# Token convolution, normalisation, self-attention and low-band feed-forward over eight batches

A Trainium2 kernel in raw Bass, and a series of changes to it. Each change is traced through the code, then its result is given.

Each of eight batches passes through a five-tap convolution with ReLU, a batch normalisation, a residual self-attention with layer norms, and a GELU feed-forward on a pairwise-averaged band whose change is added back. PE does all matrix products and transposes into PSUM; the scalar and vector engines evacuate PSUM, normalise and split values into high and low parts; Pool adds residuals and makes low parts; the sync queue loads and stores. The attention blocks overlap neighbouring batches, with double buffers indexed by batch parity such as `h[u]`, `z[u]`, `g[u]` and `o[u]`. The feed-forward tail chains `hidden`, `gelu`, `split_g`, `project`, `band_change`, `spread` and `finish` for each batch. Ordering across engines, and much of it within one engine, is by counting semaphores that the code raises with `then_inc` and awaits with `wait_ge`.

## The inputs

The reference program's inputs, by name, type and shape:

~~~text
x: float32 [8, 750, 80]
L0_tok_W: float32 [128, 400]
L0_tok_b: float32 [128]
L0_tok_gamma: float32 [128]
L0_tok_beta: float32 [128]
L0_ffn_fc1_w: float32 [512, 128]
L0_ffn_fc1_b: float32 [512]
L0_ffn_fc2_w: float32 [64, 512]
L0_ffn_fc2_b: float32 [64]
~~~

## The kernel

This version passes the check below. Parts that the changes do not touch are left out, as marked.

~~~python
import concourse.bass as bass
from concourse import mybir
from contextlib import ExitStack
FP32 = mybir.dt.float32
F32R = mybir.dt.float32r
FP16 = mybir.dt.float16
ALU = mybir.AluOpType
ACT = mybir.ActivationFunctionType
B, L, D = 8, 750, 80
TAPS = 5
C = 128
HID = 512
T = L - (TAPS - 1)
NP = T // 2
P = 128
EPS = 1e-5
NB = -(-NP // P)
NT = 2 * NB
ROWS = [min(P, NP - P * j) for j in range(NB)]
NPE = NP + 1
TPAD = NP + P * NB
ZW = 2 * NPE + P
PF = 2 * D
PB = PF - P
SPAN = 3
NPX = L // 2
XROWS = [min(P, NPX - P * j) for j in range(NB)]
XW = P + SPAN * PB
WPAD = D + P + SPAN * PF
X_DMAS = 5
KC = HID // P
CH = C // 2
RSQRT_STEPS = 10
LN_STEPS = 5 + RSQRT_STEPS
WARM_START = 9
WARM_NORM, WARM_Z = 12, 18
SHIFT = -64.0
def tower_kernel(nc, x, tok_w, tok_b, tok_gamma, tok_beta, fc1_w, fc1_b, fc2_w, fc2_b, consts, out):
    ctx = ExitStack()
    with ctx:
        def sb(name, shape, dt=FP32):
            return ctx.enter_context(nc.sbuf_tensor(name, shape, dt))
        def ps(name, shape, dt=FP32):
            return ctx.enter_context(nc.psum_tensor(name, shape, dt))
        def sem(name):
            return ctx.enter_context(nc.semaphore(name))
        warm = sb("warm", [P, 512], FP16)
        cst = sb("cst", [P, 2 * P])
        interp2, dup = cst[:, 0:P], cst[:, P:2 * P]
# ... lines 50 to 176 left out
        o_mm = sem("o_mm")
        rden_ok, h2_ok, n_ok = sem("rden_ok"), sem("h2_ok"), sem("n_ok")
        q_ok, ll2_ok, ll_hi_ok, ll_lo_ok = sem("q_ok"), sem("ll2_ok"), sem("ll_hi_ok"), sem("ll_lo_ok")
        r_ok = sem("r_ok")
        ll_tr = sem("ll_tr")
        ll_t_ok = sem("ll_t_ok")
        f_mm = sem("f_mm")
        g_ok = sem("g_ok")
        g_hi_dve, g_hi_act = sem("g_hi_dve"), sem("g_hi_act")
        g_lo_dve, g_lo_pool = sem("g_lo_dve"), sem("g_lo_pool")
        u_mm, u_ok, d_mm, o_ok = sem("u_mm"), sem("u_ok"), sem("d_mm"), sem("o_ok")
        block = ctx.enter_context(nc.Block())
        x_v = x.rearrange("b (p two) d -> b p (two d)", two=2)
        out_v = out.rearrange("b (p two) c -> b p (two c)", two=2)
        FULL = P * (NB - 1)
        def tile_cols(i):
            return (i // NB) * NP + (i % NB) * P
        @block.sync
        def _(sp):
            def load_x(b, u):
                sp.dma_start(xin[u][:, 0:NB - 1, 0:PF], x_v[b, 0:FULL, :].rearrange("(j p) n -> p j n", p=P))\
                  .then_inc(x_in[u], 16)
                sp.dma_start(xin[u][0:XROWS[-1], NB - 1, 0:PF], x_v[b, FULL:NPX, :]).then_inc(x_in[u], 16)
                for s in range(1, SPAN):
                    sp.dma_start(xin[u][:, 0:NB - 1, P + s * PB:P + (s + 1) * PB],
                                 x_v[b, s:s + FULL, P:PF].rearrange("(j p) n -> p j n", p=P)).then_inc(x_in[u], 16)
                at = x_v[b, FULL + 1:FULL + 2, P:PF].offset
                sp.dma_start(xin[u][0:ROWS[-1], NB - 1, PF:XW].rearrange("p (s n) -> p s n", n=PB),
                             bass.AP(tensor=x.tensor, offset=at, ap=[[PF, ROWS[-1]], [PF, SPAN - 1], [1, PB]]))\
                  .then_inc(x_in[u], 16)
            load_x(0, 0)
            load_x(1, 1)
            sp.dma_start(bias_c[:, :], tok_b.rearrange("(p a) -> p a", a=1)).then_inc(bias_in, 16)
            sp.wait_ge(x_tr, 1)
            load_x(2, 0)
            sp.dma_start(cst[:, :], consts[:, 0:2 * P]).then_inc(cst_in, 16)
            sp.dma_start(fc1_rows[:, :, :], fc1_w.rearrange("(k p) c -> p k c", p=P)).then_inc(fc_in, 16)
            sp.dma_start(fc2_rows[:, :], fc2_w).then_inc(fc_in, 16)
            sp.wait_ge(x_tr, 2)
            load_x(3, 1)
            for col, src in ((gamma_c, tok_gamma), (beta_c, tok_beta)):
                sp.dma_start(col[:, :], src.rearrange("(p a) -> p a", a=1)).then_inc(col_in, 16)
            for k in range(KC):
                sp.dma_start(fc1_bias[:, k:k + 1], fc1_b[P * k:P * k + P].rearrange("(p a) -> p a", a=1))\
                  .then_inc(col_in, 16)
            sp.dma_start(fc2_bias[0:CH, :], fc2_b.rearrange("(p a) -> p a", a=1)).then_inc(col_in, 16)
            with sp.Fori(2, B // 2) as i:
                for u in range(2):
                    sp.wait_ge(x_tr, 2 * i + u - 1)
                    load_x(2 * i + u, u)
            def store(b, u, turn):
                sp.wait_ge(o_ok, b + 1)
                sp.dma_start(out_v[b, 0:FULL, :].rearrange("(j p) n -> p j n", p=P),
                             o[u][:, 0:NB - 1, :, :].rearrange("p j t c -> p j (t c)"))\
                  .then_inc(out_done[u], 16)
                sp.dma_start(out_v[b, FULL:NP, :],
                             o[u][0:ROWS[-1], NB - 1, :, :].rearrange("p t c -> p (t c)"))\
                  .then_inc(out_done[u], 16)
            with sp.Fori(0, B // 2) as i:
                for u in range(2):
                    store(2 * i + u, u, i)
            for u in range(2):
                sp.wait_ge(out_done[u], 32 * (B // 2))
        @block.gpsimd
        def _(pool):
            pool.memset(shift_c[:, :], SHIFT).then_inc(cleared, 1)
            pool.memset(wpad[:, 0:D], 0.0)
            pool.memset(wpad[:, D + TAPS * D:], 0.0).then_inc(cleared, 1)
            for u in range(2):
                pool.memset(xa_hi[u][:, NPX:NPX + 1].bitcast(FP32), 0.0)
                pool.memset(xa_lo[u][:, NPX:NPX + 1].bitcast(FP32), 0.0)
                pool.memset(xb_hi[u][:, NP:NPE].bitcast(FP32), 0.0)
                pool.memset(xb_lo[u][:, NP:NPE].bitcast(FP32), 0.0)
            pool.memset(y[:, B * T:], 0.0)
            pool.memset(zt_hi[:, 2 * NPE:], 0.0)
            pool.memset(zt_lo[:, 2 * NPE:], 0.0)
            pool.memset(e[:, :, T:], 1.0)
            pool.memset(u_sb[0][:, NPE:], 0.0)
            pool.memset(u_sb[1][:, NPE:], 0.0).then_inc(r_ok, 1)
            for u in range(2):
                pool.memset(z[u][:, :, C:C + 1], 1.0).then_inc(cleared, 1)
            pool.wait_ge(folded_ok, 1)
            pool.tensor_tensor(fc2_hl[:, :, 1, :], fc2_raw.rearrange("p (k c) -> p k c", c=CH),
                               fc2_hl[:, :, 0, :].bitcast(FP32), ALU.subtract)
            pool.tensor_tensor(fc1_lo[:, :], fc1_raw, fc1_hi[:, :].bitcast(FP32), ALU.subtract)\
                .then_inc(fold_ok, 1)
            def residual(b):
                pool.wait_ge(n_ok, b + 1)
                pool.tensor_tensor(r[:, b, :, :].rearrange("p t c -> p (t c)"),
                                   h2[:, :, :].rearrange("p t c -> p (t c)"),
                                   n[:, :, :].rearrange("p t c -> p (t c)"), ALU.add).then_inc(r_ok, 1)
            with pool.Fori(0, B - 1) as b:
                residual(b)
            def split_g(b, u):
                if not (isinstance(b, int) and b < 2):
                    pool.wait_ge(u_mm, b - 1)
                for k in range(KC - 1):
                    pool.wait_ge(g_hi_act, (KC - 1) * b + k + 1)
                    pool.tensor_tensor(g_lo[u][:, k, :], g[u][:, k, :],
                                       g_hi[u][:, k, :].bitcast(FP32), ALU.subtract).then_inc(g_lo_pool, 1)
            for b in range(B):
                split_g(b, b % 2)
                if b == 4:
                    residual(B - 1)
        @block.tensor
        def _(pe):
            def keep_warm(products):
                for _ in range(products):
                    nc.tensor.matmul(warm_ps, warm[:, 0:P], warm[:, :], start=True, stop=True)
            def transpose_w(par):
                off = D * (1 - par)
                for s in range(SPAN):
                    nc.tensor.transpose(wt_ps[:, par, s, :], wpad[:, off + PF * s:off + PF * s + P], ident)
                if par == 0:
                    pe.wait_ge(wb_ok, 1)
                nc.tensor.transpose(wt_ps[0:SPAN * PB, par, SPAN, :],
                                    wb[:, par, :, :].rearrange("p s n -> p (s n)"), ident).then_inc(wt_tr, 1)
            def transpose_x(b, u, turn):
                pe.wait_ge(x_in[u], 16 * X_DMAS * (turn + 1))
                if not (isinstance(b, int) and b == 0):
                    pe.wait_ge(x_lo_ok, b)
                for j in range(NB):
                    last = nc.tensor.transpose(xa_ps[:, P * j:P * j + XROWS[j]], xin[u][0:XROWS[j], j, 0:P],
                                               ident[0:XROWS[j], 0:XROWS[j]])
                if isinstance(b, int) and b == 0:
# ... lines 302 to 360 left out
            pe.wait_ge(fct_ok, 1)
            nc.tensor.matmul(fold_ps, interp2, fc1_t[:, :], start=True, stop=True).then_inc(fold_mm, 1)
            def start_attention():
                pe.wait_ge(y_ok, 2 * B)
                keep_warm(WARM_NORM)
                pe.wait_ge(x_lo_ok, B)
                for par in range(2):
                    if par == 0:
                        pe.wait_ge(h_ch_ok, 1)
                    else:
                        pe.wait_ge(h_ch_odd_ok, 1)
                    for j in range(NB):
                        at = par * NP + P * j
                        last = nc.tensor.transpose(h0_ps[:, par, j, :], h_ch[:, at:at + P], ident)
                    last.then_inc(h_even_tr if par == 0 else h_tr, 1)
                keep_warm(WARM_Z)
                pe.wait_ge(ident16_ok, 1)
                pe.wait_ge(h_ok, 1)
                pe.wait_ge(folded_ok, 1)
                for part, zs in enumerate((z_hi, z_lo)):
                    for par in range(2):
                        if part == 0:
                            pe.wait_ge(z_hi_ok if par == 0 else z_hi_odd_ok, 1)
                        else:
                            pe.wait_ge(z_lo_even_ok if par == 0 else z_lo_ok, 1)
                        for j in range(NB):
                            rows = min(P, NPE - P * j)
                            last = nc.tensor.transpose(zt0_ps[part][par][:, P * j:P * j + rows],
                                                       zs[0:rows, NB * par + j, :],
                                                       ident16[0:rows, 0:rows])
                        last.then_inc(z_even_tr if par == 0 else z_tr, 1)
            def transpose_h(b):
                pe.wait_ge(h_ch_ok, b + 1)
                pe.wait_ge(zt_hi_ok, b)
                pe.wait_ge(zt_lo_ok, b)
                if not (isinstance(b, int) and b == 1):
                    pe.wait_ge(ll_t_ok, b - 1)
                for i in range(NT):
                    at = tile_cols(i)
                    last = nc.tensor.transpose(h_ps[:, i, :], h_ch[:, at:at + P], ident)
                last.then_inc(h_tr, 1)
# ... lines 402 to 413 left out
            def transpose_ll(b, dst):
                pe.wait_ge(ll_lo_ok, b + 1)
                for j in range(NB):
                    rows = min(P, NPE - P * j)
                    last = nc.tensor.transpose(dst[:, P * j:P * j + rows],
                                               ll_hl[0:rows, j, :, :].rearrange("p a c -> p (a c)").bitcast(FP32),
                                               ident[0:rows, 0:rows])
                last.then_inc(ll_tr, 1)
# ... lines 422 to 432 left out
            def attend(b, zu, i):
                par, j = i // NB, i % NB
                if j == 0:
                    if isinstance(b, int) and b == 0:
                        pe.wait_ge(y_ok, 2 * B)
                    else:
                        pe.wait_ge(h2_ok, 2 * b - 1 + par)
                for k in range(NT):
                    if i == 0:
                        pe.wait_ge(e_ok, NT * b + k + 1)
                    rows = ROWS[k % NB]
                    last = nc.tensor.matmul(o_ps[:, par, j * (C + 1):(j + 1) * (C + 1)],
                                            e[0:rows, k, tile_cols(i):tile_cols(i) + P],
                                            z[zu][0:rows, k, :], start=(k == 0), stop=(k == NT - 1))
                if j == NB - 1:
                    last.then_inc(o_mm, 1)
            def hidden(b):
                pe.wait_ge(ll_t_ok, b + 2)
                for k in range(KC):
                    if isinstance(b, int) and b == 0:
                        pe.wait_ge(e_ok, B * NT)
                    else:
                        pe.wait_ge(g_ok, KC * b - (KC - 1) + k)
                    rhs = ll_t[:, b, :]
                    nc.tensor.matmul(f_ps[:, k, 0:NPE], fc1_hi[:, P * k:P * k + P], rhs, start=True, stop=False)
                    nc.tensor.matmul(f_ps[:, k, 0:NPE], fc1_lo[:, P * k:P * k + P], rhs, start=False, stop=True)\
                      .then_inc(f_mm, 1)
            def attention(b, u, first=False, last=False):
                pe.wait_ge(zt_hi_ok, b + 1)
                pe.wait_ge(zt_lo_ok, b + 1)
                scores(b, 0)
                scores(b, 1)
                if not last:
                    transpose_h(b + 1)
                for i in range(2, NT):
                    scores(b, i)
                attend(b, u, 0)
                attend(b, u, 1)
                if last:
                    pe.wait_ge(fold_ok, 1)
                    hidden(0)
                attend(b, u, 2)
                attend(b, u, 3)
                if last:
                    hidden(1)
                else:
                    pe.wait_ge(h_ok, b + 2)
                    transpose_z(b + 1)
                attend(b, u, 4)
                if not first:
                    if not last:
                        pe.wait_ge(zt_hi_ok, b + 2)
                    transpose_ll(b - 1, ll_ps)
                attend(b, u, 5)
            start_attention()
            attention(0, 0, first=True)
            with pe.Fori(0, B // 2 - 1) as i:
                attention(2 * i + 1, 1)
                attention(2 * i + 2, 0)
            attention(B - 1, 1, last=True)
            def project(b, u):
                if isinstance(b, int) and b < 2:
                    pe.wait_ge(ll_t_ok, B)
                else:
                    pe.wait_ge(u_ok, b - 1)
                for k in range(KC):
                    if k == KC - 1:
                        pe.wait_ge(g_hi_dve, b + 1)
                    else:
                        pe.wait_ge(g_hi_act, (KC - 1) * b + k + 1)
                    lhs = fc2_hl[:, k, :, :].rearrange("p a c -> p (a c)")
                    nc.tensor.matmul(u_ps[:, u, 0:NPE], lhs, g_hi[u][:, k, :], start=(k == 0), stop=False)
                    if k == KC - 1:
                        pe.wait_ge(g_lo_dve, b + 1)
                    else:
                        pe.wait_ge(g_lo_pool, (KC - 1) * b + k + 1)
                    last = nc.tensor.matmul(u_ps[:, u, 0:NPE], lhs, g_lo[u][:, k, :], start=False, stop=(k == KC - 1))
                last.then_inc(u_mm, 1)
            def spread(b, u):
                pe.wait_ge(u_ok, b + 1)
                if isinstance(b, int) and b == 0:
                    pe.wait_ge(h2_ok, 2 * B)
                elif b > 1:
                    pe.wait_ge(o_ok, b - 1)
                for j in range(NB):
                    last = nc.tensor.matmul(d_ps[:, u, C * j:C * j + C], u_sb[u][:, P * j:P * j + P], dup,
                                            start=True, stop=True)
                last.then_inc(d_mm, 1)
            hidden(2)
            project(0, 0)
            project(1, 1)
            hidden(3)
            spread(0, 0)
            project(2, 0)
            hidden(4)
            spread(1, 1)
            project(3, 1)
            spread(2, 0)
            hidden(5)
            project(4, 0)
            pe.wait_ge(o_ok, 2)
            transpose_ll(B - 1, ll_last_ps)
            hidden(6)
            pe.wait_ge(ll_t_ok, B + 1)
            spread(3, 1)
            project(5, 1)
            spread(4, 0)
            hidden(7)
            project(6, 0)
            spread(5, 1)
            project(7, 1)
            spread(6, 0)
            spread(7, 1)
        @block.scalar
        def _(act):
            act.dma_start(ident, consts[:, 2 * P:3 * P]).then_inc(ident_in, 16)
            act.dma_start(wpad[:, D:D + TAPS * D], tok_w).then_inc(w_in, 16)
            act.wait_ge(cleared, 1)
            nc.scalar.activation(bn_half[:, :], shift_c[:, :], ACT.Exp).then_inc(table_ok, 1)
            nc.scalar.activation(ln_off[:, 0:1], shift_c[:, :], ACT.Copy).then_inc(ll_t_ok, 1)
            def weights_hi(par):
                act.wait_ge(wt_tr, par + 1)
                nc.scalar.activation(w_hi[:, par, 0:SPAN, :], wt_ps[:, par, 0:SPAN, :], ACT.Copy)
                nc.scalar.activation(w_hi[0:SPAN * PB, par, SPAN, :], wt_ps[0:SPAN * PB, par, SPAN, :], ACT.Copy)\
                  .then_inc(w_hi_ok, 1)
            def frames_hi(b, u):
                if isinstance(b, int) and b == 0:
                    act.wait_ge(xa0_tr, 1)
                    nc.scalar.activation(xa_hi[u][:, 0:NPX], xa_ps, ACT.Copy).then_inc(xa0_hi_ok, 1)
                    act.wait_ge(x_tr, 1)
                else:
                    act.wait_ge(x_tr, b + 1)
                    if not (isinstance(b, int) and b == 1):
                        act.wait_ge(y_mm, 2 * b - 2)
                    nc.scalar.activation(xa_hi[u][:, 0:NPX], xa_ps, ACT.Copy)
                nc.scalar.activation(xb_hi[u][:, 0:NP], xb_ps, ACT.Copy).then_inc(x_hi_ok, 1)
            def relu(b):
                for par in range(2):
                    act.wait_ge(y_mm, 2 * b + par + 1)
                    nc.scalar.activation(y[:, bass.ds(b * T + par * NP, NP)], y_ps[:, par, 0:NP], ACT.Relu,
                                         bias=bias_c[:, :]).then_inc(y_ok, 1)
# ... lines 574 to 584 left out
            relu(B - 1)
            nc.scalar.activation(ident16[:, :], ident, ACT.Copy).then_inc(ident16_ok, 1)
            act.wait_ge(col_in, 16 * (3 + KC))
            act.wait_ge(fct_tr, 1)
            nc.scalar.activation(fc1_t[:, :], fc1t_ps, ACT.Copy).then_inc(fct_ok, 1)
            nc.scalar.activation(fc2_hl[:, :, 0, :], fc2t_ps.rearrange("p (k c) -> p k c", c=CH), ACT.Copy)
            nc.scalar.activation(fc2_raw, fc2t_ps, ACT.Copy)
            act.wait_ge(fold_mm, 1)
            nc.scalar.activation(fc1_hi[:, :], fold_ps, ACT.Copy)
            nc.scalar.activation(fc1_raw, fold_ps, ACT.Copy).then_inc(folded_ok, 1)
            def normalise_channels(b):
                act.wait_ge(h_tr, b)
                nc.scalar.activation(h_ch[:, :], y[:, bass.ds(b * T, TPAD)], ACT.Identity,
                                     bias=bn_shift[:, :], scale=bn_scale[:, :]).then_inc(h_ch_ok, 1)
            def copy_h(b, u):
                act.wait_ge(h_tr, b + 1)
                if not (isinstance(b, int) and b < 2):
                    act.wait_ge(h2_ok, 2 * b - 2)
                nc.scalar.activation(h[u][:, :, :], h_ps, ACT.Copy).then_inc(h_ok, 1)
            def exponentials(b, i):
                act.wait_ge(s_mm, NT * b + i + 1)
                if i == 0 and not (isinstance(b, int) and b == 0):
                    act.wait_ge(o_mm, 2 * b)
                nc.scalar.activation(e[:, i, 0:T].rearrange("p (a n) -> p a n", a=2), s_ps[:, i % 2, :, 0:NP],
                                     ACT.Exp, bias=shift_c[:, :]).then_inc(e_ok, 1)
            def copy_zt_hi(b):
                act.wait_ge(z_tr, 2 * b + 1)
                if not (isinstance(b, int) and b == 0):
                    act.wait_ge(s_mm, NT * b)
                nc.scalar.activation(zt_hi[:, 0:2 * NPE], zt_ps[:, 0, 0:2 * NPE], ACT.Copy).then_inc(zt_hi_ok, 1)
            def second_norm(b):
                act.wait_ge(off_ok, b + 1)
                act.wait_ge(r_ok, b + 1)
                for i in range(NT):
                    last = nc.scalar.activation(n[:, i, :], h2[:, i, :], ACT.Identity,
                                                bias=ln_off[:, i:i + 1], scale=ln_rstd[:, i:i + 1])
                last.then_inc(n_ok, 1)
            def copy_ll(b, src):
                act.wait_ge(ll_tr, b + 2)
                nc.scalar.activation(ll_t[:, b, :], src, ACT.Copy).then_inc(ll_t_ok, 1)
            def attention(b, u, first=False, last=False):
                exponentials(b, 0)
                exponentials(b, 1)
                if not last:
                    copy_h(b + 1, 1 - u)
                for i in range(2, NT):
                    exponentials(b, i)
                if not last and not (isinstance(b, int) and b == B - 2):
                    normalise_channels(b + 2)
                if not first:
                    second_norm(b - 1)
                if not last:
                    copy_zt_hi(b + 1)
                if last:
                    gelu(0, 0)
                    gelu(1, 1)
                if not first:
                    copy_ll(b - 1, ll_ps)
            def gelu(b, u):
                for k in range(KC):
                    act.wait_ge(f_mm, KC * b + k + 1)
                    if k == 0 and not (isinstance(b, int) and b < 2):
                        act.wait_ge(g_lo_dve, b - 1)
                        act.wait_ge(g_lo_pool, (KC - 1) * (b - 1))
                    nc.scalar.activation(g[u][:, k, :], f_ps[:, k, 0:NPE], ACT.Gelu,
                                         bias=fc1_bias[:, k:k + 1]).then_inc(g_ok, 1)
                    if k == 1 and not (isinstance(b, int) and b < 2):
                        act.wait_ge(u_mm, b - 1)
                    if k > 0:
                        act.wait_ge(g_ok, KC * b + k)
                        nc.scalar.activation(g_hi[u][:, k - 1, :], g[u][:, k - 1, :], ACT.Copy)\
                          .then_inc(g_hi_act, 1)
            def start_attention():
                act.wait_ge(bn_ok, 2)
                nc.scalar.activation(h_ch[:, 0:NB * P], y[:, 0:NB * P], ACT.Identity,
                                     bias=bn_shift[:, :], scale=bn_scale[:, :]).then_inc(h_ch_ok, 1)
                for par in range(2):
                    if par == 0:
                        act.wait_ge(st_even_ok, 1)
                    else:
                        act.wait_ge(st2_ok, 1)
                    last = nc.scalar.activation(h[0][:, NB * par:NB * par + NB, :], h0_ps[:, par, :, :], ACT.Copy)
                last.then_inc(h_ok, 1)
                normalise_channels(1)
                act.wait_ge(h_ok, 1)
                act.wait_ge(off0_ok, 1)
                for i in range(NB, NT):
                    last = nc.scalar.activation(z[0][:, i, 0:C], h[0][:, i, :], ACT.Identity,
                                                bias=ln_off[:, i:i + 1], scale=ln_rstd[:, NT + i:NT + i + 1])
                last.then_inc(z_odd_ok, 1)
                act.wait_ge(z_odd_ok, 1)
                nc.scalar.activation(z_hi[:, NB:NT, :], z[0][:, NB:NT, 0:C], ACT.Copy).then_inc(z_hi_odd_ok, 1)
                act.wait_ge(z_even_tr, 1)
                nc.scalar.activation(zt_hi[:, 0:NPE], zt0_ps[0][0], ACT.Copy)
                act.wait_ge(z_tr, 1)
                nc.scalar.activation(zt_hi[:, NPE:2 * NPE], zt0_ps[0][1], ACT.Copy).then_inc(zt_hi_ok, 1)
            start_attention()
            attention(0, 0, first=True)
            with act.Fori(0, B // 2 - 2) as i:
                attention(2 * i + 1, 1)
                attention(2 * i + 2, 0)
            attention(B - 3, 1)
            attention(B - 2, 0)
            attention(B - 1, 1, last=True)
            gelu(2, 0)
            gelu(3, 1)
            gelu(4, 0)
            second_norm(B - 1)
            gelu(5, 1)
            copy_ll(B - 1, ll_last_ps)
            gelu(6, 0)
            gelu(7, 1)
        @block.vector
        def _(dve):
            nc.vector.memset(warm[:, :], 0.0).then_inc(warm_ok, 1)
            nc.vector.memset(fc2_bias[CH:, :], 0.0)
            dve.wait_ge(w_in, 16)
            dve.wait_ge(cleared, 2)
            for par in range(2):
                at = D * (1 - par) + P
                last = nc.vector.tensor_copy(
                    wb[:, par, :, :], wpad[:, at:at + SPAN * PF].rearrange("p (s n) -> p s n", n=PF)[:, :, 0:PB])
            last.then_inc(wb_ok, 1)
            def frames_lo(b, u):
                if isinstance(b, int) and b == 0:
                    dve.wait_ge(xa0_hi_ok, 1)
                else:
                    dve.wait_ge(x_hi_ok, b + 1)
                nc.vector.tensor_tensor(xa_lo[u][:, 0:NPX], xa_ps, xa_hi[u][:, 0:NPX].bitcast(FP32), ALU.subtract)
                if isinstance(b, int) and b == 0:
                    dve.wait_ge(x_hi_ok, 1)
                nc.vector.tensor_tensor(xb_lo[u][:, 0:NP], xb_ps, xb_hi[u][:, 0:NP].bitcast(FP32), ALU.subtract)\
                  .then_inc(x_lo_ok, 1)
            def channel_stats(b):
                for par in range(2):
                    dve.wait_ge(y_ok, 2 * b + par + 1)
                    nc.vector.bn_stats(bn[:, bass.ds(2 * b + par, 1), :].rearrange("p a s -> p (a s)"),
                                       y[:, bass.ds(b * T + par * NP, NP)]).then_inc(y_st, 1)
            def weights_lo(par):
                dve.wait_ge(w_hi_ok, par + 1)
                nc.vector.tensor_tensor(w_lo[:, par, 0:SPAN, :], wt_ps[:, par, 0:SPAN, :],
                                        w_hi[:, par, 0:SPAN, :].bitcast(FP32), ALU.subtract)
                nc.vector.tensor_tensor(w_lo[0:SPAN * PB, par, SPAN, :], wt_ps[0:SPAN * PB, par, SPAN, :],
                                        w_hi[0:SPAN * PB, par, SPAN, :].bitcast(FP32), ALU.subtract)\
                  .then_inc(w_lo_ok, 1)
# ... lines 730 to 742 left out
            def link(instruction):
                nonlocal at
                at = at + 1
                instruction.then_inc(bn_step, 1)
                dve.wait_ge(bn_step, at)
            dve.wait_ge(y_st, 2 * B)
            dve.wait_ge(table_ok, 1)
            dve.wait_ge(col_in, 16 * (3 + KC))
            mean, var = bn_mv[:, 0:1], bn_mv[:, 1:2]
            yk = [bn_y[:, k:k + 1] for k in range(8)]
# ... lines 753 to 770 left out
                def link(instruction):
                    nonlocal at
                    at = at + 1
                    instruction.then_inc(done, 1)
                    dve.wait_ge(done, at)
# ... lines 776 to 787 left out
            def add_attention(b, u):
                for par in range(2):
                    dve.wait_ge(o_mm, 2 * b + par + 1)
                    ov = o_ps[:, par, 0:NB * (C + 1)].rearrange("p (j c) -> p j c", c=C + 1)
                    nc.vector.reciprocal(rden[:, NB * par:NB * par + NB], ov[:, :, C]).then_inc(rden_ok, 1)
                    dve.wait_ge(rden_ok, 2 * b + par + 1)
                    if par == 0:
                        dve.wait_ge(r_ok, b + 1)
                    for j in range(NB):
                        i = NB * par + j
                        last = nc.vector.scalar_tensor_tensor(h2[:, i, :], ov[:, j, 0:C], rden[:, i:i + 1],
                                                              h[u][:, i, :], ALU.mult, ALU.add)
                    last.then_inc(h2_ok, 1)
                dve.wait_ge(h2_ok, 2 * b + 2)
                for i in range(NT):
                    last = nc.vector.bn_stats(ln[:, i, :], h2[:, i, :])
                last.then_inc(st2_ok, 1)
            def first_stats(b, u):
                dve.wait_ge(h_ok, b + 1)
                for i in range(NT):
                    last = nc.vector.bn_stats(ln[:, NT + i, :], h[u][:, i, :])
                last.then_inc(st2_ok, 1)
            def layer_norms(lo, hi, turn, stats):
                at = LN_STEPS * turn
                dve.wait_ge(st2_ok, stats)
                nc.vector.tensor_tensor(ln_dif[:, lo:hi], ln[:, lo:hi, 1], ln[:, lo:hi, 4], ALU.subtract)\
                  .then_inc(ln_step, 1)
                nc.vector.tensor_tensor(ln_sum[:, lo:hi, :], ln[:, lo:hi, 1:3], ln[:, lo:hi, 4:6], ALU.add)\
                  .then_inc(ln_step, 1)
                dve.wait_ge(ln_step, at + 1)
                nc.vector.scalar_tensor_tensor(ln_sq[:, lo:hi], ln_dif[:, lo:hi], C / 4.0, ln_dif[:, lo:hi],
                                               ALU.mult, ALU.mult).then_inc(ln_step, 1)
                dve.wait_ge(ln_step, at + 3)
                nc.vector.scalar_tensor_tensor(ln_var[:, lo:hi], ln_sq[:, lo:hi], C * EPS, ln_sum[:, lo:hi, 1],
                                               ALU.add, ALU.add).then_inc(ln_step, 1)
                nc.vector.tensor_scalar(ln_mean[:, lo:hi], ln_sum[:, lo:hi, 0], 0.5, None, ALU.mult)\
                  .then_inc(ln_step, 1)
                dve.wait_ge(ln_step, at + 5)
                rsqrt(ln_rstd[:, lo:hi], ln_var[:, lo:hi], [ln_y[:, k, lo:hi] for k in range(7)],
                      float(C) ** 0.5, ln_step, at + 5)
            def second_offsets():
                nc.vector.scalar_tensor_tensor(ln_off[:, :], ln_mean[:, 0:NT], -1.0, ln_rstd[:, 0:NT],
                                               ALU.mult, ALU.mult).then_inc(off_ok, 1)
            def band(b):
                dve.wait_ge(n_ok, b + 1)
                nc.vector.tensor_tensor(q[:, :, :], n[:, 0:NB, :], n[:, NB:NT, :], ALU.add).then_inc(q_ok, 1)
                dve.wait_ge(q_ok, b + 1)
                qv = q[:, :, :].rearrange("p j (c two) -> p j c two", two=2)
                nc.vector.tensor_tensor(ll2[:, :, :], qv[:, :, :, 0], qv[:, :, :, 1], ALU.add).then_inc(ll2_ok, 1)
                dve.wait_ge(ll2_ok, b + 1)
                dve.wait_ge(ll_tr, b + 1)
                nc.vector.tensor_scalar(ll_hl[:, :, 0, :], ll2[:, :, :], 0.5, None, ALU.mult).then_inc(ll_hi_ok, 1)
                dve.wait_ge(ll_hi_ok, b + 1)
                nc.vector.scalar_tensor_tensor(ll_hl[:, :, 1, :], ll2[:, :, :], 0.5,
                                               ll_hl[:, :, 0, :].bitcast(FP32), ALU.mult, ALU.subtract)\
                  .then_inc(ll_lo_ok, 1)
# ... lines 844 to 857 left out
            def copy_zt_lo(b):
                if not (isinstance(b, int) and b == 0):
                    dve.wait_ge(s_mm, NT * b)
                dve.wait_ge(z_tr, 2 * b + 2)
                nc.vector.tensor_copy(zt_lo[:, 0:2 * NPE], zt_ps[:, 1, 0:2 * NPE]).then_inc(zt_lo_ok, 1)
            def attention(b, u, first=False, last=False):
                if not first:
                    add_attention(b - 1, 1 - u)
                if not last:
                    first_stats(b + 1, 1 - u)
                layer_norms(NT if first else 0, NT if last else 2 * NT, b + 1, 2 * b + 2 if not last else 2 * B - 1)
                if not first:
                    second_offsets()
                if not last:
                    first_norm(b + 1, 1 - u)
                if not first:
                    band(b - 1)
                if not last:
                    copy_zt_lo(b + 1)
            def start_attention():
                nc.vector.tensor_scalar(h_ch[:, NB * P:], y[:, NB * P:TPAD], bn_scale[:, :], bn_shift[:, :],
                                        ALU.mult, ALU.add).then_inc(h_ch_odd_ok, 1)
                for par in range(2):
                    dve.wait_ge(h_even_tr if par == 0 else h_tr, 1)
                    for j in range(NB):
                        last = nc.vector.bn_stats(ln[:, NT + NB * par + j, :], h0_ps[:, par, j, :])
                    last.then_inc(st_even_ok if par == 0 else st2_ok, 1)
                layer_norms(NT, 2 * NT, 0, 1)
                nc.vector.scalar_tensor_tensor(ln_off[:, :], ln_mean[:, NT:], -1.0, ln_rstd[:, NT:],
                                               ALU.mult, ALU.mult).then_inc(off0_ok, 1)
                dve.wait_ge(h_ok, 1)
                for i in range(NB):
                    last = nc.vector.tensor_scalar(z[0][:, i, 0:C], h[0][:, i, :], ln_mean[:, NT + i:NT + i + 1],
                                                   ln_rstd[:, NT + i:NT + i + 1], ALU.subtract, ALU.mult)
                last.then_inc(z_ok, 1)
                dve.wait_ge(z_ok, 1)
                nc.vector.tensor_copy(z_hi[:, 0:NB, :], z[0][:, 0:NB, 0:C]).then_inc(z_hi_ok, 1)
                dve.wait_ge(z_hi_ok, 1)
                nc.vector.tensor_tensor(z_lo[:, 0:NB, :], z[0][:, 0:NB, 0:C], z_hi[:, 0:NB, :], ALU.subtract)\
                  .then_inc(z_lo_even_ok, 1)
                dve.wait_ge(z_hi_odd_ok, 1)
                nc.vector.tensor_tensor(z_lo[:, NB:NT, :], z[0][:, NB:NT, 0:C], z_hi[:, NB:NT, :], ALU.subtract)\
                  .then_inc(z_lo_ok, 1)
                dve.wait_ge(z_even_tr, 2)
                nc.vector.tensor_copy(zt_lo[:, 0:NPE], zt0_ps[1][0])
                dve.wait_ge(z_tr, 2)
                nc.vector.tensor_copy(zt_lo[:, NPE:2 * NPE], zt0_ps[1][1]).then_inc(zt_lo_ok, 1)
            dve.wait_ge(bn_ok, 2)
            start_attention()
            attention(0, 0, first=True)
            with dve.Fori(0, B // 2 - 1) as i:
                attention(2 * i + 1, 1)
                attention(2 * i + 2, 0)
            attention(B - 1, 1, last=True)
            def split_g(b, u):
                if not (isinstance(b, int) and b < 2):
                    dve.wait_ge(u_mm, b - 1)
                dve.wait_ge(g_ok, KC * b + KC)
                k = KC - 1
                nc.vector.tensor_copy(g_hi[u][:, k, :], g[u][:, k, :]).then_inc(g_hi_dve, 1)
                dve.wait_ge(g_hi_dve, b + 1)
                nc.vector.tensor_tensor(g_lo[u][:, k, :], g[u][:, k, :], g_hi[u][:, k, :].bitcast(FP32),
                                        ALU.subtract).then_inc(g_lo_dve, 1)
            def band_change(b, u):
                dve.wait_ge(u_mm, b + 1)
                if not (isinstance(b, int) and b < 2):
                    dve.wait_ge(d_mm, b - 1)
                dve.wait_ge(ll_t_ok, b + 2)
                nc.vector.scalar_tensor_tensor(u_sb[u][:, 0:NPE], u_ps[:, u, 0:NPE], fc2_bias[:, :],
                                               ll_t[:, b, :].bitcast(FP32), ALU.add, ALU.subtract)\
                  .then_inc(u_ok, 1)
            def finish(b, u):
                dve.wait_ge(d_mm, b + 1)
                dve.wait_ge(r_ok, b + 2)
                if b >= 2:
                    dve.wait_ge(out_done[u], 32 * (b // 2))
                dv = d_ps[:, u, 0:NB * C].rearrange("p (j c) -> p j c", c=C)
                rv = r[:, b, :, :]
                for par in range(2):
                    last = nc.vector.tensor_tensor(o[u][:, :, par, :], dv, rv[:, NB * par:NB * par + NB, :],
                                                   ALU.add)
                last.then_inc(o_ok, 1)
            split_g(0, 0)
            split_g(1, 1)
            add_attention(B - 1, 1)
            split_g(2, 0)
            band_change(0, 0)
            band_change(1, 1)
            layer_norms(0, NT, B + 1, 2 * B)
            second_offsets()
            split_g(3, 1)
            finish(0, 0)
            band_change(2, 0)
            finish(1, 1)
            split_g(4, 0)
            band_change(3, 1)
            finish(2, 0)
            band(B - 1)
            split_g(5, 1)
            band_change(4, 0)
            finish(3, 1)
            split_g(6, 0)
            band_change(5, 1)
            finish(4, 0)
            split_g(7, 1)
            band_change(6, 0)
            finish(5, 1)
            band_change(7, 1)
            finish(6, 0)
            finish(7, 1)
_INS = ['x', 'L0_tok_W', 'L0_tok_b', 'L0_tok_gamma', 'L0_tok_beta', 'L0_ffn_fc1_w', 'L0_ffn_fc1_b',
        'L0_ffn_fc2_w', 'L0_ffn_fc2_b']
def _shape_constants():
    import numpy as np
    pos = np.linspace(0.0, 1.0, C, dtype=np.float32) * np.float32(CH - 1)
    i0 = np.clip(np.floor(pos).astype(np.int32), 0, CH - 2)
    w = pos - i0.astype(np.float32)
    a = np.zeros((C, CH), np.float32)
    a[np.arange(C), i0] += np.float32(1.0) - w
    a[np.arange(C), i0 + 1] += w
    half = np.zeros((CH, C), np.float32)
    half[np.arange(C) // 2, np.arange(C)] = 0.5
    return np.concatenate([a, a, np.concatenate([half, half], 0), np.eye(P, dtype=np.float32)], 1)
def kernel(**inputs):
    import numpy as _np
    import concourse.bacc as _bacc
    from concourse import mybir as _mybir
    from concourse.bass_utils import run_bass_kernel_spmd as _run
    nc = _bacc.Bacc("TRN2", target_bir_lowering=False, num_devices=1)
    arrays, args = {}, []
# ... lines 988 to 990 left out
    for name, a in arrays.items():
        args.append(nc.dram_tensor(name, a.shape, _mybir.dt.from_np(a.dtype), kind="ExternalInput").ap())
    args.append(nc.dram_tensor("out", (B, T, C), _mybir.dt.float32, kind="ExternalOutput").ap())
# ... lines 994 to 997 left out
~~~

## The check

Each version is built for the chip and then run in the instruction-level simulator with its race detector on. The run must end, and the outputs must be finite and agree with the reference within bounds. A version can fail by a data race (a PSUM bank conflict among them), a semaphore race, a deadlock, NaN or inf, wrong values, a read of memory that it has not written, or a refusal by the build. The simulator fills memory that was never written with NaN and refuses most reads of bytes that still belong to an earlier tile.

## Change 1, to the kernel above

~~~diff
--- before.py
+++ after.py
@@ -274,10 +274,14 @@
                     pool.wait_ge(g_hi_act, (KC - 1) * b + k + 1)
                     pool.tensor_tensor(g_lo[u][:, k, :], g[u][:, k, :],
                                        g_hi[u][:, k, :].bitcast(FP32), ALU.subtract).then_inc(g_lo_pool, 1)
-            for b in range(B):
-                split_g(b, b % 2)
-                if b == 4:
-                    residual(B - 1)
+            split_g(0, 0)
+            split_g(1, 1)
+            split_g(2, 0)
+            residual(B - 1)
+            split_g(3, 1)
+            with pool.Fori(2, B // 2) as i:
+                for u in range(2):
+                    split_g(2 * i + u, u)
         @block.tensor
         def _(pe):
             def keep_warm(products):
@@ -512,37 +516,31 @@
                 pe.wait_ge(u_ok, b + 1)
                 if isinstance(b, int) and b == 0:
                     pe.wait_ge(h2_ok, 2 * B)
-                elif b > 1:
+                elif isinstance(b, int) and b == 1:
+                    pe.wait_ge(ll_t_ok, B + 1)
+                else:
                     pe.wait_ge(o_ok, b - 1)
                 for j in range(NB):
                     last = nc.tensor.matmul(d_ps[:, u, C * j:C * j + C], u_sb[u][:, P * j:P * j + P], dup,
                                             start=True, stop=True)
                 last.then_inc(d_mm, 1)
+            project(0, 0)
             hidden(2)
-            project(0, 0)
             project(1, 1)
+            spread(0, 0)
             hidden(3)
-            spread(0, 0)
             project(2, 0)
-            hidden(4)
+            pe.wait_ge(h2_ok, 2 * B)
+            transpose_ll(B - 1, ll_last_ps)
             spread(1, 1)
-            project(3, 1)
-            spread(2, 0)
-            hidden(5)
-            project(4, 0)
-            pe.wait_ge(o_ok, 2)
-            transpose_ll(B - 1, ll_last_ps)
-            hidden(6)
-            pe.wait_ge(ll_t_ok, B + 1)
-            spread(3, 1)
-            project(5, 1)
-            spread(4, 0)
-            hidden(7)
-            project(6, 0)
-            spread(5, 1)
-            project(7, 1)
-            spread(6, 0)
-            spread(7, 1)
+            with pe.Fori(2, B // 2) as i:
+                for u in range(2):
+                    hidden(2 * i + u)
+                    project(2 * i + u - 1, 1 - u)
+                    spread(2 * i + u - 2, u)
+            project(B - 1, 1)
+            spread(B - 2, 0)
+            spread(B - 1, 1)
         @block.scalar
         def _(act):
             act.dma_start(ident, consts[:, 2 * P:3 * P]).then_inc(ident_in, 16)
@@ -687,13 +685,12 @@
             attention(B - 2, 0)
             attention(B - 1, 1, last=True)
             gelu(2, 0)
+            second_norm(B - 1)
             gelu(3, 1)
-            gelu(4, 0)
-            second_norm(B - 1)
-            gelu(5, 1)
             copy_ll(B - 1, ll_last_ps)
-            gelu(6, 0)
-            gelu(7, 1)
+            with act.Fori(2, B // 2) as i:
+                for u in range(2):
+                    gelu(2 * i + u, u)
         @block.vector
         def _(dve):
             nc.vector.memset(warm[:, :], 0.0).then_inc(warm_ok, 1)
@@ -926,11 +923,11 @@
                 nc.vector.scalar_tensor_tensor(u_sb[u][:, 0:NPE], u_ps[:, u, 0:NPE], fc2_bias[:, :],
                                                ll_t[:, b, :].bitcast(FP32), ALU.add, ALU.subtract)\
                   .then_inc(u_ok, 1)
-            def finish(b, u):
+            def finish(b, u, turn):
                 dve.wait_ge(d_mm, b + 1)
                 dve.wait_ge(r_ok, b + 2)
-                if b >= 2:
-                    dve.wait_ge(out_done[u], 32 * (b // 2))
+                if not (isinstance(b, int) and b < 2):
+                    dve.wait_ge(out_done[u], 32 * turn)
                 dv = d_ps[:, u, 0:NB * C].rearrange("p (j c) -> p j c", c=C)
                 rv = r[:, b, :, :]
                 for par in range(2):
@@ -940,31 +937,26 @@
             split_g(0, 0)
             split_g(1, 1)
             add_attention(B - 1, 1)
-            split_g(2, 0)
-            band_change(0, 0)
-            band_change(1, 1)
             layer_norms(0, NT, B + 1, 2 * B)
             second_offsets()
+            band_change(0, 0)
+            split_g(2, 0)
+            band_change(1, 1)
+            band(B - 1)
             split_g(3, 1)
-            finish(0, 0)
+            finish(0, 0, 0)
             band_change(2, 0)
-            finish(1, 1)
-            split_g(4, 0)
-            band_change(3, 1)
-            finish(2, 0)
-            band(B - 1)
-            split_g(5, 1)
-            band_change(4, 0)
-            finish(3, 1)
-            split_g(6, 0)
-            band_change(5, 1)
-            finish(4, 0)
-            split_g(7, 1)
-            band_change(6, 0)
-            finish(5, 1)
-            band_change(7, 1)
-            finish(6, 0)
-            finish(7, 1)
+            finish(1, 1, 0)
+            with dve.Fori(2, B // 2) as i:
+                split_g(2 * i, 0)
+                band_change(2 * i - 1, 1)
+                finish(2 * i - 2, 0, i - 1)
+                split_g(2 * i + 1, 1)
+                band_change(2 * i, 0)
+                finish(2 * i - 1, 1, i - 1)
+            band_change(B - 1, 1)
+            finish(B - 2, 0, B // 2 - 1)
+            finish(B - 1, 1, B // 2 - 1)
 _INS = ['x', 'L0_tok_W', 'L0_tok_b', 'L0_tok_gamma', 'L0_tok_beta', 'L0_ffn_fc1_w', 'L0_ffn_fc1_b',
         'L0_ffn_fc2_w', 'L0_ffn_fc2_b']
 def _shape_constants():
~~~

The change reorders the tail after the last attention block on all four compute engines and rolls most of it into `Fori` loops, moving `transpose_ll(B - 1, ll_last_ps)` ahead of `spread(1, 1)`. Two things are to be checked: whether `ll_last_ps` is written and read apart from every other use of its PSUM space, and whether the reordered waits across the engines form no cycle.

`copy_ll(B - 1, ll_last_ps)` reads `ll_last_ps` after `ll_tr` 9, the count that `transpose_ll(B - 1, ll_last_ps)` raises. Ahead of that write `pe.wait_ge(h2_ok, 2 * B)` shows that the vector engine has made its last read of `o_ps`. Behind it `spread(1, 1)`, the first product into `d_ps[:, 1]`, waits for `ll_t_ok` at `B + 1` = 9: one early increment and eight copies, the last being this one. Write and read are fenced on both sides.

`transpose_ll` needs `band(B - 1)`, which needs `n_ok` 8 from `second_norm(B - 1)`. That stands behind `gelu(2, 0)`, which needs `hidden(2)`, `u_mm` 1 and batch 0's splits; it also needs `off_ok` 8 and `r_ok` 8, both raised ahead of batch 2's work. `gelu(3, 1)` needs `hidden(3)`, issued before the transpose, and then `copy_ll` frees `spread(1, 1)`.

In the loops `hidden(b)` needs `gelu(b - 1)`, `project(b - 1)` needs that batch's splits, and `spread(b - 2)` needs `band_change(b - 2)` and `finish(b - 4)`. Every wait points to earlier work, so no circle closes.

Verdict: it passes the check.

Result: the version passed the check.

## Change 2, to the kernel above

~~~diff
--- before.py
+++ after.py
@@ -274,10 +274,14 @@
                     pool.wait_ge(g_hi_act, (KC - 1) * b + k + 1)
                     pool.tensor_tensor(g_lo[u][:, k, :], g[u][:, k, :],
                                        g_hi[u][:, k, :].bitcast(FP32), ALU.subtract).then_inc(g_lo_pool, 1)
-            for b in range(B):
-                split_g(b, b % 2)
-                if b == 4:
-                    residual(B - 1)
+            split_g(0, 0)
+            split_g(1, 1)
+            split_g(2, 0)
+            residual(B - 1)
+            split_g(3, 1)
+            with pool.Fori(2, B // 2) as i:
+                for u in range(2):
+                    split_g(2 * i + u, u)
         @block.tensor
         def _(pe):
             def keep_warm(products):
@@ -666,7 +670,6 @@
                     last = nc.scalar.activation(h[0][:, NB * par:NB * par + NB, :], h0_ps[:, par, :, :], ACT.Copy)
                 last.then_inc(h_ok, 1)
                 normalise_channels(1)
-                act.wait_ge(h_ok, 1)
                 act.wait_ge(off0_ok, 1)
                 for i in range(NB, NT):
                     last = nc.scalar.activation(z[0][:, i, 0:C], h[0][:, i, :], ACT.Identity,
~~~

The change rolls the later `split_g` calls on `pool` into a loop with `residual(B - 1)` after `split_g(2, 0)`, and removes `act.wait_ge(h_ok, 1)` from the scalar engine's `start_attention`. Two things are to be checked: whether the scalar engine's reads of `h[0]` are ordered after its writes, and whether `n_ok` can reach `B` before `split_g(3, 1)` has run.

In `start_attention` the scalar engine fills `h[0]` from `h0_ps` in two activations, and the second, for slots 3 to 5, carries `last.then_inc(h_ok, 1)`. The `z[0]` loop over `range(NB, NT)` reads exactly those slots. With `act.wait_ge(h_ok, 1)` gone, what precedes it is `normalise_channels(1)`, which waits for `h_tr` 1, and `act.wait_ge(off0_ok, 1)`. PE raises `h_tr` after transposing `h_ch`. The vector engine raises `off0_ok` from `bn_stats` over `h0_ps`, before its own `dve.wait_ge(h_ok, 1)`. The read of `h[0]` races the write.

On `pool`, `residual(B - 1)` needs `n_ok` 8. `second_norm(B - 1)` follows `gelu(4, 0)`, which asks for `g_lo_pool` 9, `g_lo_dve` 3, `u_mm` 3 and `hidden(4)`. Nine Pool increments are those of batches 0 to 2, and `hidden(4)` stands before `project(3, 1)` on PE. So `n_ok` reaches 8 without `split_g(3, 1)`, and that place holds. The unordered `h[0]` read alone breaks this version.

Verdict: it fails with a data race.

Result: the version failed with a data race.

~~~text
RaceCondition: Single-core race (core 0)
READ(h0) without proper synchronization with prior op WRITE(h0) which is Activation instruction #49, but this READ is only synchronized with Activation instructions through #47.
Prior Instruction I-1467 : ACT Activation wait:S[st2_ok]>=1 out=[dt.float32@h0_set+384:[[768, 128], [1, 384]]] in=[dt.float32@bank67_set+512:[[1024, 128], [1, 384]], 0, 1, 0] func=ActivationFunctionType.Copy  update:S[h_ok]++1
Current Instruction I-1471 : ACT Activation wait:S[off0_ok]>=1 out=[dt.float32@z0_set+387:[[774, 128], [1, 128]]] in=[dt.float32@h0_set+384:[[768, 128], [1, 128]], dt.float32@ln_off_set+3:[[6, 128], [1, 1]], dt.float32@ln_rstd_set+9:[[12, 128], [1, 1]], 0] func=ActivationFunctionType.Identity 
~~~

## Change 3, to the kernel above

~~~diff
--- before.py
+++ after.py
@@ -34,6 +34,7 @@
 LN_STEPS = 5 + RSQRT_STEPS
 WARM_START = 9
 WARM_NORM, WARM_Z = 12, 18
+WHOLE = 2
 SHIFT = -64.0
 def tower_kernel(nc, x, tok_w, tok_b, tok_gamma, tok_beta, fc1_w, fc1_b, fc2_w, fc2_b, consts, out):
     ctx = ExitStack()
@@ -191,6 +192,10 @@
         FULL = P * (NB - 1)
         def tile_cols(i):
             return (i // NB) * NP + (i % NB) * P
+        def split_count(b, k):
+            return (KC - 1) * b + k + 1 + (1 if b > WHOLE else 0)
+        def last_count(b):
+            return b + 1 if b < WHOLE else b
         @block.sync
         def _(sp):
             def load_x(b, u):
@@ -270,13 +275,13 @@
             def split_g(b, u):
                 if not (isinstance(b, int) and b < 2):
                     pool.wait_ge(u_mm, b - 1)
-                for k in range(KC - 1):
-                    pool.wait_ge(g_hi_act, (KC - 1) * b + k + 1)
+                for k in range(KC if b == WHOLE else KC - 1):
+                    pool.wait_ge(g_hi_act, split_count(b, k))
                     pool.tensor_tensor(g_lo[u][:, k, :], g[u][:, k, :],
                                        g_hi[u][:, k, :].bitcast(FP32), ALU.subtract).then_inc(g_lo_pool, 1)
             for b in range(B):
                 split_g(b, b % 2)
-                if b == 4:
+                if b == 5:
                     residual(B - 1)
         @block.tensor
         def _(pe):
@@ -457,6 +462,24 @@
                     nc.tensor.matmul(f_ps[:, k, 0:NPE], fc1_hi[:, P * k:P * k + P], rhs, start=True, stop=False)
                     nc.tensor.matmul(f_ps[:, k, 0:NPE], fc1_lo[:, P * k:P * k + P], rhs, start=False, stop=True)\
                       .then_inc(f_mm, 1)
+            def project(b, u):
+                if isinstance(b, int) and b < 2:
+                    pe.wait_ge(ll_t_ok, B)
+                else:
+                    pe.wait_ge(u_ok, b - 1)
+                for k in range(KC):
+                    if k == KC - 1 and b != WHOLE:
+                        pe.wait_ge(g_hi_dve, last_count(b))
+                    else:
+                        pe.wait_ge(g_hi_act, split_count(b, k))
+                    lhs = fc2_hl[:, k, :, :].rearrange("p a c -> p (a c)")
+                    nc.tensor.matmul(u_ps[:, u, 0:NPE], lhs, g_hi[u][:, k, :], start=(k == 0), stop=False)
+                    if k == KC - 1 and b != WHOLE:
+                        pe.wait_ge(g_lo_dve, last_count(b))
+                    else:
+                        pe.wait_ge(g_lo_pool, split_count(b, k))
+                    last = nc.tensor.matmul(u_ps[:, u, 0:NPE], lhs, g_lo[u][:, k, :], start=False, stop=(k == KC - 1))
+                last.then_inc(u_mm, 1)
             def attention(b, u, first=False, last=False):
                 pe.wait_ge(zt_hi_ok, b + 1)
                 pe.wait_ge(zt_lo_ok, b + 1)
@@ -643,9 +666,9 @@
             def gelu(b, u):
                 for k in range(KC):
                     act.wait_ge(f_mm, KC * b + k + 1)
-                    if k == 0 and not (isinstance(b, int) and b < 2):
-                        act.wait_ge(g_lo_dve, b - 1)
-                        act.wait_ge(g_lo_pool, (KC - 1) * (b - 1))
+                    if k == 0 and b >= 2:
+                        act.wait_ge(g_lo_dve, last_count(b - 2))
+                        act.wait_ge(g_lo_pool, split_count(b - 1, -1))
                     nc.scalar.activation(g[u][:, k, :], f_ps[:, k, 0:NPE], ACT.Gelu,
                                          bias=fc1_bias[:, k:k + 1]).then_inc(g_ok, 1)
                     if k == 1 and not (isinstance(b, int) and b < 2):
@@ -654,6 +677,10 @@
                         act.wait_ge(g_ok, KC * b + k)
                         nc.scalar.activation(g_hi[u][:, k - 1, :], g[u][:, k - 1, :], ACT.Copy)\
                           .then_inc(g_hi_act, 1)
+                if b == WHOLE:
+                    act.wait_ge(g_ok, KC * b + KC)
+                    nc.scalar.activation(g_hi[u][:, KC - 1, :], g[u][:, KC - 1, :], ACT.Copy)\
+                      .then_inc(g_hi_act, 1)
             def start_attention():
                 act.wait_ge(bn_ok, 2)
                 nc.scalar.activation(h_ch[:, 0:NB * P], y[:, 0:NB * P], ACT.Identity,
@@ -915,7 +942,7 @@
                 dve.wait_ge(g_ok, KC * b + KC)
                 k = KC - 1
                 nc.vector.tensor_copy(g_hi[u][:, k, :], g[u][:, k, :]).then_inc(g_hi_dve, 1)
-                dve.wait_ge(g_hi_dve, b + 1)
+                dve.wait_ge(g_hi_dve, last_count(b))
                 nc.vector.tensor_tensor(g_lo[u][:, k, :], g[u][:, k, :], g_hi[u][:, k, :].bitcast(FP32),
                                         ALU.subtract).then_inc(g_lo_dve, 1)
             def band_change(b, u):
@@ -939,12 +966,11 @@
                 last.then_inc(o_ok, 1)
             split_g(0, 0)
             split_g(1, 1)
+            band_change(0, 0)
             add_attention(B - 1, 1)
-            split_g(2, 0)
-            band_change(0, 0)
-            band_change(1, 1)
             layer_norms(0, NT, B + 1, 2 * B)
             second_offsets()
+            band_change(1, 1)
             split_g(3, 1)
             finish(0, 0)
             band_change(2, 0)
~~~

The change hands the last-chunk split of batch `WHOLE` to the scalar engine and `pool`, adds counting helpers and a `project` definition, and reorders the vector tail and `residual(B - 1)`. Two things are to be checked: whether the counts that the tail's `project` calls wait for match the increments of `g_hi_dve`, `g_hi_act`, `g_lo_dve` and `g_lo_pool`, and whether `band_change(0, 0)` can finish before `add_attention(B - 1, 1)`.

A second `def project(b, u):` still stands after `attention(B - 1, 1, last=True)`. It rebinds the name before the tail's calls, so they use its waits: `b + 1` for `g_hi_dve` and `g_lo_dve`, `(KC - 1) * b + k + 1` for the others. The vector engine no longer runs `split_g(2, 0)`. Chunk 3 of batch 2 goes to `pool`, whose `split_g(2, 0)` now makes four increments and ends at `g_lo_pool` 10.

`project(2, 0)` waits for `g_lo_pool` 7, 8 and 9, then for chunk 3 on `g_lo_dve` 3. That third increment now comes from `split_g(3, 1)`. It depends on `gelu(3, 1)`, which asks for `split_count(2, -1)` = 6 of `g_lo_pool`. No wait on this path asks for 10, so the matmul's read of `g_lo[0][:, 3, :]` races Pool's write. Further on, `project(7, 1)` would wait for `g_hi_dve` 8 while only seven increments exist; batch 2 is met first.

`band_change(0, 0)` needs `u_mm` 1 and `ll_t_ok` 2. `project(0, 0)` needs batch 0's splits and `ll_t_ok` 8, none of which follows `add_attention(B - 1, 1)`, so it can finish.

Verdict: it fails with a data race.

Result: the version failed with a data race.

~~~text
RaceCondition: Single-core race (core 0)
READ(g_lo0) without proper synchronization with prior op WRITE(g_lo0) which is Pool instruction #43, but this READ is only synchronized with Pool instructions through #42.
Prior Instruction I-248 :  PL TensorTensor wait:S[g_hi_act]>=10 out=[dt.float32r@g_lo0_set+1122:[[1496, 128], [1, 374]]] in=[dt.float32@g0_set+1122:[[1496, 128], [1, 374]], dt.float32@g_hi0_set+1122:[[1496, 128], [1, 374]]] op=AluOpType.subtract  update:S[g_lo_pool]++1
Current Instruction I-1158 :  PE Matmult wait:S[g_lo_dve]>=3 out=[dt.float32@bank67_set:[[1024, 128], [1, 374]]] in=[dt.float32r@g_lo0_set+1122:[[1496, 128], [1, 374]], dt.float32r@fc2_hl_set+384:[[512, 128], [1, 128]]] start_tensor_calc=False stop_tensor_calc=True tile_size=(128, 128) tile_position=(0, 0)  update:S[u_mm]++1
~~~
